# A change to a kernel

A Trainium2 kernel in Tile. Each change is traced through the code before it is run; then its result is given, and at the end why.

## The inputs

From the reference program:

~~~python
kernel_name = 'mk_cond_resid_d2_seqx_r8_66e575'
~~~

The reference program's inputs, by name, type and shape:

~~~text
x: float32 [8, 128, 512]
itok_B_0_15: int32 [8]
itok_Bx16_0_63: int32 [8, 16]
itok_B_207_1644: int32 [8]
L0_cond_weight: float32 [16, 512, 512]
L1_cond_Wq: float32 [4096, 512]
L1_cond_Wk: float32 [1024, 512]
L1_cond_Wv: float32 [1024, 512]
L1_cond_Wo: float32 [512, 4096]
L1_cond_q_norm_w: float32 [128]
L1_cond_k_norm_w: float32 [128]
L1_cond_k_cache: float32 [64, 32, 8, 128]
L1_cond_v_cache: float32 [64, 32, 8, 128]
~~~

## The kernel

This version passes the check below. Parts that the changes do not touch are left out, as marked.

~~~python
import math
from contextlib import ExitStack
import numpy as np
import concourse.bass as bass
import concourse.tile as tile
from concourse import mybir
from concourse.masks import make_identity
from concourse._compat import with_exitstack
FP = mybir.dt.float32
I32 = mybir.dt.int32
AF = mybir.ActivationFunctionType
ALU = mybir.AluOpType
AX = mybir.AxisListType
PSUM = bass.MemoryType.PSUM
P = 128
B = 8
S = 128
HID = 512
KC = HID // P
D = 128
HQ, HK = 32, 8
REP = HQ // HK
PAGES, PSIZE, NPP = 64, 32, 16
L = NPP * PSIZE
LC = L // P
LA = L + S
Q4 = P // 4
NC = LA // P
QK = LA // 4
NADAPT = 16
G = 4
GK = HK // G
GQ = HQ // G
THETA = 10000.0
EPS = 1e-6
SCALE = 1.0 / float(np.sqrt(D))
FAR = 1e30
# ... lines 38 to 40 left out
ROUND = 1.5 * 2**23
PI_BELOW = 3.1415925
# ... lines 43 to 61 left out
):
    nc = tc.nc
    H2 = D // 2
    GW = GK * D
    def pool(name, bufs=1, **kw):
        return ctx.enter_context(tc.tile_pool(name=name, bufs=bufs, **kw))
# ... lines 68 to 70 left out
    facing = pool("facing", 2)
    lora = pool("lora")
    cache = pool("cache")
    values_p = pool("values", 2)
    news = pool("news", 3)
    work = pool("work")
    probs = pool("probs", 3)
    turned = pool("turned", 2)
    pts = pool("pts")
    small = pool("small", 2)
    xch = pool("xch", 3, space=bass.MemoryType.DRAM)
    ps_sc = pool("ps_sc", 2, space=PSUM)
    ps_mm = pool("ps_mm", 4, space=PSUM)
    ctx.enter_context(tc.manual_schedule())
    ids_i = const.tile([P, B], I32, name="ids_i")
    nc.sync.dma_start(out=ids_i, in_=adapter_ids.partition_broadcast(P))
    acc = [const.tile([P, HID], FP, name=f"acc_{b}") for b in range(B)]
    x1T = [const.tile([P, KC, S], FP, name=f"x1T_{b}") for b in range(B)]
    def load_x(b, eng=None):
        (eng or nc.sync).dma_start(out=acc[b], in_=x[b])
    load_x(0, nc.scalar)
    len_i = const.tile([P, B], I32, name="len_i")
    nc.scalar.dma_start(out=len_i, in_=seqlens.partition_broadcast(P))
    ivf = const.tile([P, H2], FP, name="ivf")
    nc.scalar.dma_start(out=ivf, in_=inv_freq.partition_broadcast(P))
    def weight_rows(kind, g, n, m=1):
        if kind == "kv":
            src = wk if n < 2 else wv
            lo = g * GW + (n % 2) * P
            return src[lo : lo + m * P, :]
        if kind in ("q0", "q1"):
            lo = (g * GQ + 4 * int(kind[1])) * D + n * P
            return wq[lo : lo + m * P, :]
        half = int(kind[1])
        lo = (g * GQ + 4 * half) * D
        return wo[n * P : (n + m) * P, lo : lo + 4 * D]
    raw = {}
    first = {}
    for kind, pl, tag in (("kv", turned, "tp"), ("lora", turned, "tp"), ("q0", pts, "pT")):
        t = pl.tile([P, 4, REP, QK], FP, tag=tag, name=f"raw_{kind}")
        first[kind] = t.rearrange("p a r k -> p (a r k)")[:, 0 : 4 * HID]
    t = wts.tile([P, 4, 4, 4, Q4], FP, tag="o1", name="raw_q1")
    first["q1"] = t.rearrange("p n b c j -> p (n b c j)")
    def load_first(kind, n, m, eng):
        eng.dma_start(
            out=first[kind][:, n * 512 : (n + m) * 512].rearrange("p (n i) -> p n i", n=m),
            in_=weight_rows(kind, 0, n, m).rearrange("(n p) i -> p n i", p=P),
        )
        for k in range(n, n + m):
            raw[kind, 0, k] = first[kind][:, k * 512 : (k + 1) * 512]
    load_first("kv", 0, 2, nc.sync)
    load_first("kv", 2, 2, nc.scalar)
    bt_i = work.tile([P, 4, S], I32, tag="oT0", name="bt_i")
    bt_i = bt_i.rearrange("p a s -> p (a s)")[:, 0 : 4 * B * LC].rearrange("p (c q) -> p c q", q=4)
    nc.scalar.dma_start(
        out=bt_i.rearrange("p c q -> p (c q)"),
        in_=block_table.rearrange("b n -> (b n)").partition_broadcast(P),
    )
    wn = const.tile([P, 2, D], FP, name="wn")
    nc.scalar.dma_start(out=wn[:, 0, :], in_=q_norm_w.partition_broadcast(P))
    nc.scalar.dma_start(out=wn[:, 1, :], in_=k_norm_w.partition_broadcast(P))
    par = const.tile([P, 1], I32, name="par")
    nc.gpsimd.iota(par, pattern=[[0, 1]], base=0, channel_multiplier=1)
    ident = const.tile([P, P], FP, name="ident")
    make_identity(nc, ident)
    inner = const.tile([P, 1], FP, name="inner")
    quad = const.tile([P, 1], FP, name="quad")
    for a in range(4):
        rows = slice(Q4 * a, Q4 * a + Q4)
        nc.gpsimd.iota(
            inner[rows, :],
            pattern=[[0, 1]],
            base=0,
            channel_multiplier=1,
            allow_small_or_imprecise_dtypes=True,
        )
        nc.gpsimd.memset(quad[rows, :], float(a))
    key_no = const.tile([P, 4, LC, Q4], FP, name="key_no")
    nc.gpsimd.iota(
        key_no,
        pattern=[[1, 4], [P, LC], [4, Q4]],
        base=0,
        channel_multiplier=0,
        allow_small_or_imprecise_dtypes=True,
    )
    mhalf = const.tile([P, GQ + GK], FP, name="mhalf")
    nc.gpsimd.memset(mhalf, -0.5)
    masks = [const.tile([P, 4, NC, Q4], FP, name=f"mask_{n}") for n in range(2)]
    for m in masks:
        nc.gpsimd.memset(m[:, :, LC, :], 0.0)
    lora_ix = const.tile([P, B], I32, name="lora_ix")
    nc.vector.scalar_tensor_tensor(
        out=lora_ix,
        in0=ids_i,
        scalar=float(HID // 4),
        in1=par.to_broadcast([P, B]),
        op0=ALU.mult,
        op1=ALU.add,
    )
    lora_rows = lora_w.rearrange("m (p j) i -> (m p) (j i)", j=4)
    lraw = {}
    def gather_lora(b, dst=None):
        if dst is None:
            dst = lora.tile([P, 4, REP, QK], FP, tag="raw", name=f"lraw_{b}")
            dst = dst.rearrange("p a r k -> p (a r k)")[:, 0 : 4 * HID]
        lraw[b] = dst
        nc.gpsimd.indirect_dma_start(
            out=dst,
            out_offset=None,
            in_=lora_rows,
            in_offset=bass.IndirectOffsetOnAxis(ap=lora_ix[:, b : b + 1], axis=0),
        )
    steps = [(g, b) for g in range(G) for b in range(B)]
    last = len(steps) - 1
    TR = 0.11
    turns_at = {}
    def at(i, s, early, f, n=4):
        turns_at.setdefault((i + s // 8, s % 8), []).append((early, n * TR, f))
    for i, (g, b) in enumerate(steps):
        if i == 0:
            at(i, 1, True, lambda: turn_x1(1))
            at(i, 3, False, lambda: turn_q(0, 1))
            at(i, 7, False, lambda: turn_q(1, 0))
            for n, h in enumerate((5, 6, 6, 7)):
                at(i, h, False, lambda n=n: turn_weights(("o0", 0, n)))
            for n, h in enumerate((7, 8, 9, 10)):
                at(i, h, False, lambda n=n: turn_weights(("o1", 0, n)))
        if i == last:
            at(i - 1, 6, False, lambda: turn_q(last, 0))
            at(i, 2, True, lambda: turn_q(last, 1))
        at(i, 2, True, lambda i=i: turn_k(i, 1), 1)
        if i < last:
            at(i, 6 if i else 7, False, lambda i=i: turn_k(i + 1, 0), 1)
        if g == 0 and b + 2 < B:
            at(i, 0, True, lambda b=b: turn_x(b + 2))
            for c in range(KC):
                at(i, c if i else c + 2, False, lambda b=b, c=c: turn_lora(b + 2, c))
            at(i, 8, True, lambda b=b: turn_x1(b + 2))
    for turns in turns_at.values():
        turns.sort(key=lambda t: not t[0])
    turns_of, turn_when, reads_at = [], {}, {}
    def read_at(slot, key):
        reads_at.setdefault(slot, []).append(key)
    for g in range(1, G):
        before = 8 * B * (g - 1)
        for k, kind in enumerate(("kv", "q0", "q1")):
            for n in range(4):
                turn_when[before + 9 + 3 * (4 * k + n)] = len(turns_of)
                turns_of.append((kind, g, n))
                h = (2, 3, 5)[k]
                read_at(before + 8 * (B - 2) + h + n, (kind, g, n))
        for k, kind in enumerate(("o0", "o1")):
            for n in range(4):
                turn_when[before + 46 + 3 * (4 * k + n)] = len(turns_of)
                turns_of.append((kind, g, n))
                read_at(8 * (B * g + 1) + k + n, (kind, g, n))
    loaded = [0]
    def load_next(eng=nc.scalar):
        if loaded[0] < len(turns_of):
            key = turns_of[loaded[0]]
            loaded[0] += 1
            t = stage.tile([P, 512], FP, tag="st", name="st_{}_{}_{}".format(*key))
            eng.dma_start(out=t, in_=weight_rows(*key))
            raw[key] = t
    gather_lora(0, first["lora"])
    load_first("q0", 0, 4, nc.gpsimd)
    gather_lora(1)
    def more_loads():
        nc.vector.memset(first["q1"][:, 0:1], 0.0)
        load_first("q1", 0, 4, nc.sync)
        load_x(1)
        load_x(2)
        for k in range(2):
            for n in range(4):
                t = (acc, x1T)[k][B - 4 + n]
                raw[f"o{k}", 0, n] = t if k == 0 else t.rearrange("p c s -> p (c s)")
                nc.sync.dma_start(out=raw[f"o{k}", 0, n], in_=weight_rows(f"o{k}", 0, n))
    val_ix = const.tile([P, G, B * LC], I32, name="val_ix")
    key_ix = const.tile([P, G, B * LC], I32, name="key_ix")
    def row_numbers():
        sel = const.tile([P, 3], FP, name="sel")
        for k in range(3):
            nc.vector.tensor_scalar(sel[:, k : k + 1], inner, 8.0 * (k + 1), None, ALU.is_ge)
        sk = const.tile([P, 1], FP, name="sk")
        nc.vector.scalar_tensor_tensor(
            out=sk, in0=inner, scalar=4.0, in1=quad, op0=ALU.mult, op1=ALU.add
        )
        for k in range(3):
            nc.vector.scalar_tensor_tensor(
                out=sk, in0=sel[:, k : k + 1], scalar=-32.0, in1=sk, op0=ALU.mult, op1=ALU.add
            )
        nc.vector.tensor_scalar(sk, sk, float(G), None, ALU.mult)
        sv = const.tile([P, 1], FP, name="sv")
        nc.vector.tensor_scalar(sv, inner, float(G), None, ALU.mult)
        temp = work.tile([P, GK, D], FP, tag="k", name="pages").rearrange("p h d -> p (h d)")
        bt_f = temp[:, 0 : 4 * B * LC].rearrange("p (c q) -> p c q", q=4)
        page = temp[:, 4 * B * LC : 5 * B * LC]
        step = temp[:, 5 * B * LC : 6 * B * LC]
        nc.vector.tensor_copy(bt_f, bt_i)
        nc.vector.tensor_copy(page, bt_f[:, :, 0])
        for k in range(3):
            nc.vector.tensor_tensor(step, bt_f[:, :, k + 1], bt_f[:, :, k], ALU.subtract)
            nc.vector.scalar_tensor_tensor(
                out=page, in0=step, scalar=sel[:, k : k + 1], in1=page, op0=ALU.mult, op1=ALU.add
            )
        nc.vector.scalar_tensor_tensor(
            out=key_ix[:, 0, :],
            in0=page,
            scalar=float(PSIZE * G),
            in1=sk.to_broadcast([P, B * LC]),
            op0=ALU.mult,
            op1=ALU.add,
        )
        for r in range(4):
            rows = slice(32 * r, 32 * r + 32)
            nc.vector.scalar_tensor_tensor(
                out=val_ix[rows, 0, :],
                in0=bt_f[rows, :, r],
                scalar=float(PSIZE * G),
                in1=sv[rows, :].to_broadcast([32, B * LC]),
                op0=ALU.mult,
                op1=ALU.add,
            )
        for g in range(1, G):
            nc.vector.tensor_scalar(key_ix[:, g, :], key_ix[:, 0, :], float(g), None, ALU.add)
            nc.vector.tensor_scalar(val_ix[:, g, :], val_ix[:, 0, :], float(g), None, ALU.add)
    CW = const.tile([P, 2, B, D], FP, name="CW")
    SW = const.tile([P, 2, B, D], FP, name="SW")
    len_f = const.tile([P, B], FP, name="len_f")
    rope = {}
    def table_set(func):
        nc.scalar.activation(rope["one"], rope["one"], func)
    rope["one"] = const.tile([P, 1], FP, name="one")
    nc.gpsimd.memset(rope["one"], 0.0)
    def rope_angles():
        nc.vector.tensor_copy(len_f, len_i)
        par_f = const.tile([P, 1], FP, name="par_f")
        nc.vector.tensor_copy(par_f, par)
        pos = const.tile([P, B], FP, name="pos")
        nc.vector.tensor_scalar(pos, len_f, par_f, None, ALU.add)
        def temp(tag):
            t = work.tile([P, 4, D], FP, tag=tag, name=f"rope_{tag}")
            return t.rearrange("p h (u d) -> p (h u) d", u=2)
        ang, turns, sin, cos = temp("q0"), temp("q1"), temp("tq0"), temp("sw")
        nc.vector.tensor_tensor(
            ang,
            pos.unsqueeze(2).to_broadcast([P, B, H2]),
            ivf.unsqueeze(1).to_broadcast([P, B, H2]),
            ALU.mult,
        )
        nc.vector.tensor_scalar(turns, ang, 1.0 / (2 * math.pi), ROUND, ALU.mult, ALU.add)
        nc.vector.tensor_scalar(turns, turns, ROUND, None, ALU.subtract)
        for part in (TWO_PI_1, TWO_PI_2, TWO_PI_3):
            nc.vector.scalar_tensor_tensor(
                out=ang, in0=turns, scalar=-part, in1=ang, op0=ALU.mult, op1=ALU.add
            )
        nc.vector.tensor_scalar(ang, ang, PI_BELOW, -PI_BELOW, ALU.min, ALU.max)
        nc.scalar.activation(sin, ang, AF.Sin)
        nc.scalar.activation(cos, ang, AF.Abs)
        rope["sin"], rope["cos"] = sin, cos
    def rope_cos():
        cos = rope["cos"]
        nc.vector.tensor_scalar(cos, cos, -1.0, math.pi / 2, ALU.mult, ALU.add)
        nc.scalar.activation(cos, cos, AF.Sin)
        table_set(AF.Exp)
    def rope_table(n):
        sin, cos = rope["sin"], rope["cos"]
        if n == 0:
            nc.vector.tensor_scalar(wn[:, 0, :], wn[:, 0, :], -SCALE, None, ALU.mult)
        w1 = wn[:, n, 0:H2].unsqueeze(1).to_broadcast([P, B, H2])
        w2 = wn[:, n, H2:D].unsqueeze(1).to_broadcast([P, B, H2])
        nc.vector.tensor_tensor(SW[:, n, :, H2:D], sin, w1, ALU.mult)
        nc.vector.scalar_tensor_tensor(
            out=SW[:, n, :, 0:H2], in0=sin, scalar=-1.0, in1=w2, op0=ALU.mult, op1=ALU.mult
        )
        nc.vector.tensor_tensor(CW[:, n, :, 0:H2], cos, w1, ALU.mult)
        nc.vector.tensor_tensor(CW[:, n, :, H2:D], cos, w2, ALU.mult)
    pending, later, to_write = [], [], []
    UNIT = 0.86
    def transposed(name, blocks, dsts, copy=None, spare=False):
        if spare:
            t = ps_sc.tile([P, 1024], FP, tag="sc", name=name)[:, 0:HID]
        else:
            t = ps_mm.tile([P, HID], FP, tag="mm", name=name)
        t = t.rearrange("p (c n) -> p c n", c=4)
        for j, blk in enumerate(blocks):
            nc.tensor.transpose(t[:, j, :], blk, ident)
        for dst, lo, n in dsts:
            (copy or nc.scalar.copy)(dst, t[:, lo : lo + n, :])
    def chunks(ap):
        return [ap[:, c * P : (c + 1) * P] for c in range(KC)]
    wT = {}
    def turn_weights(key, copy=nc.scalar.copy):
        kind, a, n = key
        if n == 0:
            wT[kind] = wts.tile([P, 4, 4, 4, Q4], FP, tag=kind, name=f"w_{kind}_{a}")
        t = ps_mm.tile([P, HID], FP, tag="mm", name="wt_{}_{}_{}".format(*key))
        rows = raw.pop(key)
        for c in range(KC):
            nc.tensor.transpose(t[:, c * P : (c + 1) * P], rows[:, c * P : (c + 1) * P], ident)
        copy(
            wT[kind][:, n, :, :, :].rearrange("p b c j -> p c b j"),
            t.rearrange("p (c b j) -> p c b j", c=4, b=4),
        )
    def weights_of(kind, c):
        return wT[kind].rearrange("p n b c j -> p (n b) c j")[:, :, c, :]
    w_dram = {}
    def send_weights(kind, a, n):
        t = facing.tile([P, 4, 4, Q4], FP, tag="tw", name=f"tw_{kind}_{a}_{n}")
        nc.vector.transpose(t, raw.pop((kind, a, n)).rearrange("p (c i a) -> p a c i", c=4, a=4))
        if n == 0:
            w_dram[kind, a] = xch.tile([4, 4, P, 4 * Q4], FP, tag=f"xw_{kind}", name=f"xw_{kind}_{a}")
        return lambda: nc.scalar.dma_start(
            out=w_dram[kind, a][n].rearrange("b (i a) x -> (b i) (a x)", a=4),
            in_=t.rearrange("p a c j -> p (a c j)"),
        )
    def receive_weights(kind, a, n):
        if n == 0:
            wT[kind] = wts.tile([P, 4, 4, 4, Q4], FP, tag=kind, name=f"w_{kind}_{a}")
        nc.scalar.dma_start(
            out=wT[kind][:, n, :, :, :].rearrange("p b c j -> p b (c j)"),
            in_=w_dram[kind, a][n].rearrange("b p x -> p b x"),
        )
    def turn_lora(b, c, copy=None, spare=False):
        if c == 0:
            wT["lora"] = lora.tile([P, KC, 4, P], FP, tag="wT", name=f"wT_{b}")
        rows = lraw[b].rearrange("p (j i) -> p j i", j=4)
        transposed(
            f"lw_{b}_{c}",
            [rows[:, j, c * P : (c + 1) * P] for j in range(4)],
            [(wT["lora"][:, c, :, :], 0, 4)],
            copy,
            spare,
        )
    def turn_x(b, copy=None):
        transposed(f"x_{b}", chunks(acc[b]), [(x1T[b], 0, 4)], copy)
    def turn_x1(b, copy=None):
        transposed(f"x1_{b}", chunks(acc[b]), [(x1T[b], 0, 4)], copy)
    def group(name, pieces, after):
        y = [None]
        def piece(k, operands):
            if k == 0:
                if len(pending) > 1:
                    run(pending)
                y[0] = ps_mm.tile([P, HID], FP, tag="mm", name=name)
            lhsT, rhs = operands()
            nc.tensor.matmul(y[0], lhsT=lhsT, rhs=rhs, start=(k == 0), stop=(k == len(pieces) - 1))
            if k == len(pieces) - 1:
                after(y[0])
        return [(UNIT, lambda k=k, o=o: piece(k, o)) for k, o in enumerate(pieces)]
    def add_to_acc(b, store=False):
        def after(y):
            def add():
                nc.vector.tensor_tensor(acc[b], y, acc[b], ALU.add)
                if store:
                    nc.sync.dma_start(out=out[b], in_=acc[b])
            pending.append(add)
        return after
    def lora_y(b):
        def after(y):
            def add():
                a = acc[b].rearrange("s (p j) -> s j p", j=4)
                nc.vector.tensor_tensor(a, y.rearrange("s (j p) -> s j p", j=4), a, ALU.add)
            pending.append(add)
        return group(
            f"y_{b}",
            [
                lambda c=c: (x1T[b][:, c, :], wT["lora"][:, c, :, :].rearrange("k j p -> k (j p)"))
                for c in range(KC)
            ],
            after,
        )
    k_rows = k_cache.rearrange("n s (g h) d -> (n s g) (h d)", g=G)
    v_rows = v_cache.rearrange("n s (g h) d -> (n s g) (h d)", g=G)
    class Step:
        def __init__(self):
            self.kT, self.qT, self.q, self.pT, self.oT = {}, {}, {}, {}, {}
            self.scaled = set()
    st = [Step() for _ in steps]
    def gather(i, dst, src, rows, c):
        g, b = steps[i]
        at = b * LC + c
        nc.gpsimd.indirect_dma_start(
            out=dst[:, c, :],
            out_offset=None,
            in_=src,
            in_offset=bass.IndirectOffsetOnAxis(ap=rows[:, g, at : at + 1], axis=0),
        )
    def gather_k(i, c):
        s = st[i]
        if c == 0:
            s.kc = cache.tile([P, LC, GW], FP, tag="kc", name=f"kc_{i}")
        gather(i, s.kc, k_rows, key_ix, c)
    def gather_v(i, c):
        s = st[i]
        if c == 0:
            s.vc = values_p.tile([P, LC, GW], FP, tag="vc", name=f"vc_{i}")
        gather(i, s.vc, v_rows, val_ix, c)
    def make_mask(i):
        b = steps[i][1]
        nc.vector.tensor_scalar(
            masks[i % 2][:, :, 0:LC, :], key_no, len_f[:, b : b + 1], FAR, ALU.is_ge, ALU.mult
        )
    by_pe = {(0, 0), (0, 1), (1, 0), (last, 0), (last, 1)}
    def rotate(i, y, dst, ss, table, n, between=None):
# ... lines 476 to 478 left out
        sq = work.tile([P, D], FP, tag="sq", name=f"sq_{i}_{table}")
# ... lines 480 to 483 left out
        sw = work.tile([P, 4, D], FP, tag="sw", name=f"sw_{i}_{table}")
# ... lines 485 to 488 left out
        elif turned_order:
            cw = work.tile([P, 4, D], FP, tag=f"tq{n}", name=f"cw_{i}_{n}")
# ... lines 491 to 511 left out
    def norm_scales(i, n, width):
        s = st[i]
        ss = s.ss[n]
        rs = small.tile([P, 6], FP, tag=f"rs{n}", name=f"rs_{i}_{n}")
        nc.gpsimd.tensor_scalar(ss[:, 0:width], ss[:, 0:width], EPS, 1.0, ALU.add, ALU.mult)
        nc.gpsimd.tensor_tensor(rs[:, 0:width], ss[:, 0:width], mhalf[:, 0:width], ALU.pow)
        def rest():
            for h in range(4):
                q = s.q[n][:, h, :]
                nc.scalar.activation(q, q, AF.Identity, scale=rs[:, h : h + 1])
            if n == 0:
                for j in range(GK):
                    nc.vector.tensor_scalar(
                        s.k[:, j, :], s.k[:, j, :], rs[:, 4 + j : 5 + j], None, ALU.mult
                    )
            s.scaled.add(n)
            if (i, n) not in by_pe:
                later.append(lambda: send_q(i, n))
        pending.append(rest)
    def project(i, what):
        g, b = steps[i]
        s = st[i]
        def after_kv(y):
            s.k = work.tile([P, GK, D], FP, tag="k", name=f"k_{i}")
            s.vn = news.tile([P, GW], FP, tag="vn", name=f"vn_{i}")
            s.ss = [
                small.tile([P, 6], FP, tag=f"ss{n}", name=f"ss_{i}_{n}") for n in range(2)
            ]
            def rest():
                nc.scalar.copy(s.vn, y[:, GW : 2 * GW])
                rotate(i, y, s.k, s.ss[0][:, 4:6], 1, 0)
            pending.append(rest)
        def after_q(n):
            def after(y):
                s.q[n] = work.tile([P, 4, D], FP, tag=f"q{n}", name=f"q_{i}_{n}")
                def rest():
                    rotate(
                        i,
                        y,
                        s.q[n],
                        s.ss[n][:, 0:4],
                        0,
                        n,
                        lambda: norm_scales(i, n, 6 if n == 0 else 4),
                    )
                pending.append(rest)
            return after
        after = after_kv if what == "kv" else after_q(int(what[1]))
        return group(
            f"pj_{i}_{what}",
            [lambda c=c: (x1T[b][:, c, :], weights_of(what, c)) for c in range(KC)],
            after,
        )
    def turn_kc(i, j, copy=None):
        s = st[i]
        s.kT[j] = work.tile([P, 4, NC, Q4], FP, tag=f"kT{j}", name=f"kT_{i}_{j}")
        t = ps_mm.tile([P, HID], FP, tag="mm", name=f"kct_{i}_{j}")
        t = t.rearrange("d (c a i) -> d c a i", c=LC, a=4)
        for c in range(LC):
            nc.tensor.transpose(
                t[:, c, :, :].rearrange("d a i -> d (a i)"), s.kc[:, c, j * D : (j + 1) * D], ident
            )
        (copy or nc.scalar.copy)(s.kT[j][:, :, 0:LC, :].rearrange("d a c i -> d c a i"), t)
    def turn_k(i, j, copy=None):
        s = st[i]
        t = ps_mm.tile([P, HID], FP, tag="mm", name=f"kt_{i}_{j}")
        t = t[:, 0:P].rearrange("d (i a) -> d i a", a=4)
        nc.tensor.transpose(t.rearrange("d i a -> d (i a)"), s.k[:, j, :], ident)
        (copy or nc.scalar.copy)(s.kT[j][:, :, LC, :].rearrange("d a i -> d i a"), t)
    def turn_q(i, n, copy=None):
        s = st[i]
        assert n in s.scaled
        s.qT[n] = work.tile([P, 4, 4, Q4], FP, tag=f"qT{n}", name=f"qT_{i}_{n}")
        t = ps_mm.tile([P, HID], FP, tag="mm", name=f"qt_{i}_{n}")
        for h in range(4):
            nc.tensor.transpose(t[:, h * S : (h + 1) * S], s.q[n][:, h, :], ident)
        (copy or nc.scalar.copy)(
            s.qT[n].rearrange("d b h q -> d h b q"), t.rearrange("d (h b q) -> d h b q", h=4, b=4)
        )
    to_read = []
    def send_k(i):
        s = st[i]
        tk = work.tile([P, 4, GK, LC * Q4], FP, tag="tk", name=f"tk_{i}")
# ... lines 595 to 599 left out
        s.xk = xch.tile([4, P, GK, LC * Q4], FP, tag="xk", name=f"xk_{i}")
# ... lines 601 to 604 left out
    def receive_k(i, j):
        s = st[i]
        s.kT[j] = work.tile([P, 4, NC, Q4], FP, tag=f"kT{j}", name=f"kT_{i}_{j}")
        nc.sync.dma_start(
            out=s.kT[j][:, :, 0:LC, :].rearrange("d b c k -> d b (c k)"),
            in_=s.xk[:, :, j, :].rearrange("b d x -> d b x"),
        )
    def send_q(i, n):
        s = st[i]
        tq = work.tile([P, 4, 4, Q4], FP, tag=f"tq{n}", name=f"tq_{i}_{n}")
        nc.vector.transpose(tq, s.q[n].rearrange("p h (a d) -> p a h d", a=4))
        xq = xch.tile([4, P, 4, Q4], FP, tag=f"xq{n}", name=f"xq_{i}_{n}")
        nc.sync.dma_start(
            out=xq.rearrange("b (i a) h q -> (b i) (a h q)", a=4),
            in_=tq.rearrange("p a h q -> p (a h q)"),
        )
        def receive():
            s.qT[n] = work.tile([P, 4, 4, Q4], FP, tag=f"qT{n}", name=f"qT_{i}_{n}")
            nc.sync.dma_start(
                out=s.qT[n].rearrange("d b h q -> d b (h q)"),
                in_=xq.rearrange("b d h q -> d b (h q)"),
            )
        to_read.append((now[0], receive))
    now = [0]
    def values(i, j):
        s = st[i]
        def operands(c):
            pT = s.pT[j].rearrange("p b r (c q) -> p c (b r) q", c=NC)
            v = s.vc[:, c, :] if c < LC else s.vn
            return v[:, j * D : (j + 1) * D], pT[:, c, :, :]
        def after(o):
            s.oT[j] = work.tile([P, REP, S], FP, tag=f"oT{j}", name=f"oT_{i}_{j}")
            pending.append(lambda: nc.scalar.copy(s.oT[j].rearrange("p h s -> p (h s)"), o))
        return group(f"o_{i}_{j}", [lambda c=c: operands(c) for c in range(NC)], after)
    def output(i):
        g, b = steps[i]
        s = st[i]
        return group(
            f"out_{i}",
            [
                lambda h=h: (s.oT[h // 4][:, h % 4, :], weights_of(f"o{h // 4}", h % 4))
                for h in range(GQ)
            ],
            add_to_acc(b, g == G - 1),
        )
    class Unit:
        pass
    def turn_p(u, r):
        if r == 0:
            u.tp = turned.tile([P, 4, REP, QK], FP, tag="tp", name=f"tp_{u.i}_{u.j}")
        nc.vector.transpose(u.tp[:, :, r, :], u.p.pop(r).rearrange("q (a k) -> q a k", a=4))
    def turn_p_pe(u, r):
        if r == 0:
            u.pT = turned.tile([P, 4, REP, QK], FP, tag="tp", name=f"pT_{u.i}_{u.j}")
            st[u.i].pT[u.j] = u.pT
        t = ps_sc.tile([P, 1024], FP, tag="sc", name=f"pt_{u.i}_{r}")
        p = u.p.pop(r)
        for c in range(NC):
            nc.tensor.transpose(t[:, c * P : (c + 1) * P], p[:, c * P : (c + 1) * P], ident)
        nc.scalar.copy(
            u.pT[:, :, r, :].rearrange("p b (c q) -> p c b q", c=NC),
            t[:, 0:LA].rearrange("p (c b q) -> p c b q", c=NC, b=4),
        )
    def send(u):
        u.scr = xch.tile([4, P, REP * QK], FP, tag="xp", name=f"xp_{u.i}_{u.j}")
        nc.sync.dma_start(
            out=u.scr.rearrange("b (i a) x -> (b i) (a x)", a=4),
            in_=u.tp.rearrange("p a r k -> p (a r k)"),
        )
    def receive(u):
        pl, tag = (lora, "raw") if u.j and u.i >= B - 3 else (pts, "pT")
        pT = pl.tile([P, 4, REP, QK], FP, tag=tag, name=f"pT_{u.i}_{u.j}")
        nc.sync.dma_start(
            out=pT.rearrange("p b r k -> p b (r k)"), in_=u.scr.rearrange("b p x -> p b x")
        )
        st[u.i].pT[u.j] = pT
    def run(queue):
        calls = list(queue)
        queue.clear()
        for f in calls:
            f()
    both = [0]
    def either(dst, src):
        both[0] += 1
        if both[0] % 2:
            nc.scalar.copy(dst, src)
        else:
            nc.vector.tensor_copy(dst, src)
    def flush(pieces=()):
        for _, f in pieces:
            f()
        while pending:
            run(pending)
    on_act, on_vec = nc.scalar.copy, nc.vector.tensor_copy
    table_set(AF.Sin)
    rope_angles()
    more_loads()
    row_numbers()
    turn_x(0, on_act)
    for n in range(4):
        turn_weights(("kv", 0, n), on_act)
    rope_cos()
    rope_table(1)
    for c in range(LC):
        gather_k(0, c)
    for c in range(LC):
        gather_v(0, c)
    for c in range(KC):
        turn_lora(0, c, on_act)
    for _, f in lora_y(0):
        f()
    for n in range(4):
        turn_weights(("q0", 0, n), on_act)
    flush()
    turn_x1(0, on_vec)
    rope_table(0)
    for n in range(2):
        turn_weights(("q1", 0, n), on_act)
    for what in ("kv", "q0"):
        for _, f in project(0, what):
            f()
        run(pending)
    for n in range(2, 4):
        turn_weights(("q1", 0, n), on_act)
    turn_x(1, on_act)
    for c in range(KC):
        turn_lora(1, c, on_act if c < 2 else on_vec, True)
    for j in range(GK):
        turn_kc(0, j, on_vec)
    run(pending)
    for c in range(LC):
        gather_k(1, c)
    gather_lora(2)
    for _, f in lora_y(1):
        f()
    for _ in range(3):
        load_next()
    turn_q(0, 0, on_act)
    turn_k(0, 0, on_act)
    run(pending)
    make_mask(0)
    make_mask(0)
    prev = None
    for i, (g, b) in enumerate(steps):
        s = st[i]
        main = []
        if i == 0:
            main += project(0, "q1")
        early = i >= B - 2
        if i and not early:
            main += values(i - 1, 0)
        if i < last:
            main += project(i + 1, "kv") + project(i + 1, "q0")
        if early:
            main += values(i - 1, 0)
        if i == last:
            main += output(i - 2)
        if g == 0 and b + 2 < B and i:
            main += lora_y(b + 2)
        if i and not early:
            main += values(i - 1, 1)
        if i < last:
            main += project(i + 1, "q1")
        if early:
            main += values(i - 1, 1)
        if i == 0:
            main += lora_y(2)
        if i and i != last - 1:
            main += output(i - 1)
        unit = None
        for h in range(8):
            j, r = h // 4, h % 4
            if r == 0:
                unit = Unit()
                unit.i, unit.j, unit.p = i, j, {}
                unit.mn, unit.sm, unit.rc = (
                    small.tile([P, REP], FP, tag=t, name=f"{t}_{i}_{j}") for t in ("mn", "sm", "rc")
                )
            sc = ps_sc.tile([P, 1024], FP, tag="sc", name=f"sc_{i}_{h}")
            for lo, hi in ((0, L), (L, LA)):
                nc.tensor.matmul(
                    sc[:, lo:hi],
                    lhsT=s.qT[j][:, r, :, :].rearrange("d h q -> d (h q)"),
                    rhs=s.kT[j].rearrange("d a c i -> d (a c i)")[:, lo:hi],
                    start=True,
                    stop=True,
                )
            p = probs.tile([P, LA], FP, tag="p", name=f"p_{i}_{h}")
            unit.p[r] = p
            one = slice(r, r + 1)
            nc.vector.tensor_tensor_reduce(
                out=p,
# ... lines 797 to 834 left out
            if h == (1 if i else 3) and i < last:
                send_k(i + 1)
            if h == 4 and i < last:
                receive_k(i + 1, 0)
            ahead = sum(c for k in range(h + 1, 8) for _, c, _ in turns_at.get((i, k), []))
            mine = sum(t[1] for t in turns)
            share = (sum(c for c, _ in main) + ahead + mine) / (8 - h) - mine
            took = 0.0
            while main and (h == 7 or took + main[0][0] / 2 <= share):
                cost, f = main.pop(0)
                f()
                took += cost
            for early, _, f in turns:
                if not early:
                    f()
            if i == last and h > 4:
                turn_p_pe(*prev)
            nc.vector.reciprocal(unit.rc[:, one], unit.sm[:, one])
            q = p
            if i == last and j == 1:
                unit.p[r] = probs.tile([P, LA], FP, tag="p", name=f"pk_{h}")
                p = p.rearrange("q (a c i) -> q a c i", a=4, c=NC)
                q = unit.p[r].rearrange("q (c i a) -> q a c i", a=4, c=NC)
            nc.gpsimd.tensor_scalar(q, p, unit.rc[:, one], 1.0, ALU.mult, ALU.mult)
            prev = (unit, r)
            if i < last:
                k = h - 2 if i else h - 4
                if k in (0, 1) and i + 1 < last:
                    gather_k(i + 2, 2 * k)
                    gather_k(i + 2, 2 * k + 1)
                if h in (5, 6):
                    gather_v(i + 1, 2 * h - 10)
                    gather_v(i + 1, 2 * h - 9)
                if h == 6:
                    pending.append(lambda i=i: make_mask(i + 1))
            if g == 0 and h == 6 and b + 3 < B:
                load_x(b + 3)
                gather_lora(b + 3)
            if 8 * i + h - 1 in turn_when:
                load_next()
    run(pending)
    pieces = output(last)
    for part in (values(last, 0), pieces[0:4], values(last, 1), pieces[4:]):
        for _, f in part:
            f()
        run(pending)
        if prev is not None:
            turn_p_pe(*prev)
            prev = None
_INS = [
    "x",
# ... lines 886 to 898 left out
_OUT = ((B, S, HID), "float32")
def _inv_freq():
    e = np.arange(0, D, 2, dtype=np.float32) / np.float32(D)
    power = np.power(THETA, e.astype(np.float64)).astype(np.float32)
    return np.float32(1.0) / power
def kernel(**inputs):
# ... lines 905 to 909 left out
    args = [
        nc.dram_tensor(name, a.shape, mybir.dt.from_np(a.dtype), kind="ExternalInput").ap()
# ... lines 912 to 914 left out
    args.append(
        nc.dram_tensor("out_0_dram", shape, mybir.dt.from_np(np.dtype(dtype)), kind="ExternalOutput").ap()
# ... lines 917 to 922 left out
~~~

## The check

Each version is built for the chip and then run in the instruction-level simulator with its race detector on. The run must end, and the outputs must be finite and agree with the reference within bounds. A version can fail by a data race, a semaphore race, a deadlock, NaN or inf, wrong values, a read of memory that it has not written, or a refusal by the build. The simulator fills memory that was never written with NaN and refuses most reads of bytes that still belong to an earlier tile. Tile gives a tile its slot at its first write; tiles of one tag take their slots in the order in which the code first writes them, while other ready work may be reordered; a deadlock over slots is found when the kernel is built.

## Change 1, to the kernel above

~~~diff
--- before.py
+++ after.py
@@ -83,7 +83,6 @@
     ps_mm = pool("ps_mm", 4, space=PSUM)
     ctx.enter_context(tc.manual_schedule())
     ids_i = const.tile([P, B], I32, name="ids_i")
-    nc.sync.dma_start(out=ids_i, in_=adapter_ids.partition_broadcast(P))
     acc = [const.tile([P, HID], FP, name=f"acc_{b}") for b in range(B)]
     x1T = [const.tile([P, KC, S], FP, name=f"x1T_{b}") for b in range(B)]
     def load_x(b, eng=None):
@@ -118,8 +117,37 @@
         )
         for k in range(n, n + m):
             raw[kind, 0, k] = first[kind][:, k * 512 : (k + 1) * 512]
+    lraw = {}
+    def load_lora(b, dst):
+        n = nc.values_load(
+            adapter_ids.unsqueeze(0)[:, b : b + 1],
+            engines=[mybir.EngineType.SP],
+            min_val=0,
+            max_val=NADAPT - 1,
+            skip_runtime_bounds_check_because="an adapter's number is below the number of adapters",
+        )
+        lraw[b] = dst
+        nc.sync.dma_start(
+            out=dst.rearrange("p (j i) -> p j i", j=4),
+            in_=lora_w[bass.ds(n, 1), :, :].rearrange("m (p j) i -> p (m j) i", j=4),
+        )
+    def lora_tile(b):
+        t = lora.tile([P, 4, REP, QK], FP, tag="raw", name=f"lraw_{b}")
+        return t.rearrange("p a r k -> p (a r k)")[:, 0 : 4 * HID]
+    load_lora(0, first["lora"])
     load_first("kv", 0, 2, nc.sync)
     load_first("kv", 2, 2, nc.scalar)
+    load_first("q0", 0, 4, nc.sync)
+    load_x(1)
+    load_lora(1, lora_tile(1))
+    load_first("q1", 0, 4, nc.sync)
+    load_x(2)
+    for k in range(2):
+        for n in range(4):
+            t = (acc, x1T)[k][B - 4 + n]
+            raw[f"o{k}", 0, n] = t if k == 0 else t.rearrange("p c s -> p (c s)")
+            nc.sync.dma_start(out=raw[f"o{k}", 0, n], in_=weight_rows(f"o{k}", 0, n))
+    nc.scalar.dma_start(out=ids_i, in_=adapter_ids.partition_broadcast(P))
     bt_i = work.tile([P, 4, S], I32, tag="oT0", name="bt_i")
     bt_i = bt_i.rearrange("p a s -> p (a s)")[:, 0 : 4 * B * LC].rearrange("p (c q) -> p c q", q=4)
     nc.scalar.dma_start(
@@ -127,8 +155,6 @@
         in_=block_table.rearrange("b n -> (b n)").partition_broadcast(P),
     )
     wn = const.tile([P, 2, D], FP, name="wn")
-    nc.scalar.dma_start(out=wn[:, 0, :], in_=q_norm_w.partition_broadcast(P))
-    nc.scalar.dma_start(out=wn[:, 1, :], in_=k_norm_w.partition_broadcast(P))
     par = const.tile([P, 1], I32, name="par")
     nc.gpsimd.iota(par, pattern=[[0, 1]], base=0, channel_multiplier=1)
     ident = const.tile([P, P], FP, name="ident")
@@ -158,24 +184,14 @@
     masks = [const.tile([P, 4, NC, Q4], FP, name=f"mask_{n}") for n in range(2)]
     for m in masks:
         nc.gpsimd.memset(m[:, :, LC, :], 0.0)
+    nc.gpsimd.dma_start(out=wn[:, 1, :], in_=k_norm_w.partition_broadcast(P))
+    nc.gpsimd.dma_start(out=wn[:, 0, :], in_=q_norm_w.partition_broadcast(P))
     lora_ix = const.tile([P, B], I32, name="lora_ix")
-    nc.vector.scalar_tensor_tensor(
-        out=lora_ix,
-        in0=ids_i,
-        scalar=float(HID // 4),
-        in1=par.to_broadcast([P, B]),
-        op0=ALU.mult,
-        op1=ALU.add,
-    )
     lora_rows = lora_w.rearrange("m (p j) i -> (m p) (j i)", j=4)
-    lraw = {}
-    def gather_lora(b, dst=None):
-        if dst is None:
-            dst = lora.tile([P, 4, REP, QK], FP, tag="raw", name=f"lraw_{b}")
-            dst = dst.rearrange("p a r k -> p (a r k)")[:, 0 : 4 * HID]
-        lraw[b] = dst
+    def gather_lora(b):
+        lraw[b] = lora_tile(b)
         nc.gpsimd.indirect_dma_start(
-            out=dst,
+            out=lraw[b],
             out_offset=None,
             in_=lora_rows,
             in_offset=bass.IndirectOffsetOnAxis(ap=lora_ix[:, b : b + 1], axis=0),
@@ -205,7 +221,7 @@
             at(i, 0, True, lambda b=b: turn_x(b + 2))
             for c in range(KC):
                 at(i, c if i else c + 2, False, lambda b=b, c=c: turn_lora(b + 2, c))
-            at(i, 8, True, lambda b=b: turn_x1(b + 2))
+            at(i, 8 if i else 9, True, lambda b=b: turn_x1(b + 2))
     for turns in turns_at.values():
         turns.sort(key=lambda t: not t[0])
     turns_of, turn_when, reads_at = [], {}, {}
@@ -215,15 +231,14 @@
         before = 8 * B * (g - 1)
         for k, kind in enumerate(("kv", "q0", "q1")):
             for n in range(4):
-                turn_when[before + 9 + 3 * (4 * k + n)] = len(turns_of)
+                turn_when[before + 9 + 5 * (4 * k + n) // 2] = len(turns_of)
                 turns_of.append((kind, g, n))
-                h = (2, 3, 5)[k]
-                read_at(before + 8 * (B - 2) + h + n, (kind, g, n))
-        for k, kind in enumerate(("o0", "o1")):
-            for n in range(4):
-                turn_when[before + 46 + 3 * (4 * k + n)] = len(turns_of)
-                turns_of.append((kind, g, n))
-                read_at(8 * (B * g + 1) + k + n, (kind, g, n))
+                read_at(before + 8 * (B - 2) + (2, 4, 7)[k] + n, (kind, g, n))
+        for n, slot in enumerate((39, 42, 45, 62, 64, 66, 68, 70)):
+            key = (f"o{n // 4}", g, n % 4)
+            turn_when[before + slot] = len(turns_of)
+            turns_of.append(key)
+            read_at(8 * (B * g + 1) + n - n // 4 * 2, key)
     loaded = [0]
     def load_next(eng=nc.scalar):
         if loaded[0] < len(turns_of):
@@ -232,22 +247,10 @@
             t = stage.tile([P, 512], FP, tag="st", name="st_{}_{}_{}".format(*key))
             eng.dma_start(out=t, in_=weight_rows(*key))
             raw[key] = t
-    gather_lora(0, first["lora"])
-    load_first("q0", 0, 4, nc.gpsimd)
-    gather_lora(1)
-    def more_loads():
-        nc.vector.memset(first["q1"][:, 0:1], 0.0)
-        load_first("q1", 0, 4, nc.sync)
-        load_x(1)
-        load_x(2)
-        for k in range(2):
-            for n in range(4):
-                t = (acc, x1T)[k][B - 4 + n]
-                raw[f"o{k}", 0, n] = t if k == 0 else t.rearrange("p c s -> p (c s)")
-                nc.sync.dma_start(out=raw[f"o{k}", 0, n], in_=weight_rows(f"o{k}", 0, n))
     val_ix = const.tile([P, G, B * LC], I32, name="val_ix")
     key_ix = const.tile([P, G, B * LC], I32, name="key_ix")
-    def row_numbers():
+    rows_of = {}
+    def row_parts():
         sel = const.tile([P, 3], FP, name="sel")
         for k in range(3):
             nc.vector.tensor_scalar(sel[:, k : k + 1], inner, 8.0 * (k + 1), None, ALU.is_ge)
@@ -262,38 +265,29 @@
         nc.vector.tensor_scalar(sk, sk, float(G), None, ALU.mult)
         sv = const.tile([P, 1], FP, name="sv")
         nc.vector.tensor_scalar(sv, inner, float(G), None, ALU.mult)
-        temp = work.tile([P, GK, D], FP, tag="k", name="pages").rearrange("p h d -> p (h d)")
+        temp = work.tile([P, 4, S], FP, tag="oT1", name="pages").rearrange("p h d -> p (h d)")
         bt_f = temp[:, 0 : 4 * B * LC].rearrange("p (c q) -> p c q", q=4)
-        page = temp[:, 4 * B * LC : 5 * B * LC]
-        step = temp[:, 5 * B * LC : 6 * B * LC]
+        rows_of.update(sel=sel, sk=sk, sv=sv, bt_f=bt_f)
+        for k, name in enumerate(("key", "step", "val")):
+            rows_of[name] = temp[:, (4 + k) * B * LC : (5 + k) * B * LC]
+    def row_numbers():
+        sel, sk, sv, bt_f = (rows_of[n] for n in ("sel", "sk", "sv", "bt_f"))
+        key, step, val = (rows_of[n] for n in ("key", "step", "val"))
         nc.vector.tensor_copy(bt_f, bt_i)
-        nc.vector.tensor_copy(page, bt_f[:, :, 0])
         for k in range(3):
-            nc.vector.tensor_tensor(step, bt_f[:, :, k + 1], bt_f[:, :, k], ALU.subtract)
-            nc.vector.scalar_tensor_tensor(
-                out=page, in0=step, scalar=sel[:, k : k + 1], in1=page, op0=ALU.mult, op1=ALU.add
-            )
-        nc.vector.scalar_tensor_tensor(
-            out=key_ix[:, 0, :],
-            in0=page,
-            scalar=float(PSIZE * G),
-            in1=sk.to_broadcast([P, B * LC]),
-            op0=ALU.mult,
-            op1=ALU.add,
-        )
+            nc.gpsimd.tensor_tensor(step, bt_f[:, :, k + 1], bt_f[:, :, k], ALU.subtract)
+            nc.gpsimd.tensor_scalar(step, step, sel[:, k : k + 1], 1.0, ALU.mult, ALU.mult)
+            nc.gpsimd.tensor_tensor(key, key if k else bt_f[:, :, 0], step, ALU.add)
+        nc.gpsimd.tensor_scalar(key, key, float(PSIZE * G), sk, ALU.mult, ALU.add)
         for r in range(4):
             rows = slice(32 * r, 32 * r + 32)
-            nc.vector.scalar_tensor_tensor(
-                out=val_ix[rows, 0, :],
-                in0=bt_f[rows, :, r],
-                scalar=float(PSIZE * G),
-                in1=sv[rows, :].to_broadcast([32, B * LC]),
-                op0=ALU.mult,
-                op1=ALU.add,
-            )
-        for g in range(1, G):
-            nc.vector.tensor_scalar(key_ix[:, g, :], key_ix[:, 0, :], float(g), None, ALU.add)
-            nc.vector.tensor_scalar(val_ix[:, g, :], val_ix[:, 0, :], float(g), None, ALU.add)
+            nc.gpsimd.tensor_scalar(
+                val[rows, :], bt_f[rows, :, r], float(PSIZE * G), sv[rows, :], ALU.mult, ALU.add
+            )
+    def row_tables(groups):
+        for g in groups:
+            nc.vector.tensor_scalar(key_ix[:, g, :], rows_of["key"], float(g), None, ALU.add)
+            nc.vector.tensor_scalar(val_ix[:, g, :], rows_of["val"], float(g), None, ALU.add)
     CW = const.tile([P, 2, B, D], FP, name="CW")
     SW = const.tile([P, 2, B, D], FP, name="SW")
     len_f = const.tile([P, B], FP, name="len_f")
@@ -406,24 +400,27 @@
         transposed(f"x_{b}", chunks(acc[b]), [(x1T[b], 0, 4)], copy)
     def turn_x1(b, copy=None):
         transposed(f"x1_{b}", chunks(acc[b]), [(x1T[b], 0, 4)], copy)
-    def group(name, pieces, after):
+    def group(name, pieces, after, width=HID):
         y = [None]
         def piece(k, operands):
             if k == 0:
                 if len(pending) > 1:
                     run(pending)
-                y[0] = ps_mm.tile([P, HID], FP, tag="mm", name=name)
+                y[0] = ps_mm.tile([P, HID], FP, tag="mm", name=name)[:, 0:width]
             lhsT, rhs = operands()
             nc.tensor.matmul(y[0], lhsT=lhsT, rhs=rhs, start=(k == 0), stop=(k == len(pieces) - 1))
             if k == len(pieces) - 1:
                 after(y[0])
         return [(UNIT, lambda k=k, o=o: piece(k, o)) for k, o in enumerate(pieces)]
-    def add_to_acc(b, store=False):
+    def add_to_acc(b, store=False, half=None):
+        cols = slice(0, HID) if half is None else slice(256 * half, 256 * half + 256)
         def after(y):
             def add():
-                nc.vector.tensor_tensor(acc[b], y, acc[b], ALU.add)
+                nc.vector.tensor_tensor(acc[b][:, cols], y, acc[b][:, cols], ALU.add)
                 if store:
-                    nc.sync.dma_start(out=out[b], in_=acc[b])
+                    (nc.scalar if half else nc.sync).dma_start(
+                        out=out[b][:, cols], in_=acc[b][:, cols]
+                    )
             pending.append(add)
         return after
     def lora_y(b):
@@ -626,7 +623,7 @@
             )
         to_read.append((now[0], receive))
     now = [0]
-    def values(i, j):
+    def values(i, j, at_once=False):
         s = st[i]
         def operands(c):
             pT = s.pT[j].rearrange("p b r (c q) -> p c (b r) q", c=NC)
@@ -634,18 +631,25 @@
             return v[:, j * D : (j + 1) * D], pT[:, c, :, :]
         def after(o):
             s.oT[j] = work.tile([P, REP, S], FP, tag=f"oT{j}", name=f"oT_{i}_{j}")
-            pending.append(lambda: nc.scalar.copy(s.oT[j].rearrange("p h s -> p (h s)"), o))
+            def copy():
+                nc.scalar.copy(s.oT[j].rearrange("p h s -> p (h s)"), o)
+            if at_once:
+                copy()
+            else:
+                pending.append(copy)
         return group(f"o_{i}_{j}", [lambda c=c: operands(c) for c in range(NC)], after)
-    def output(i):
+    def output(i, half=None):
         g, b = steps[i]
         s = st[i]
+        cols = slice(0, 16) if half is None else slice(8 * half, 8 * half + 8)
         return group(
             f"out_{i}",
             [
-                lambda h=h: (s.oT[h // 4][:, h % 4, :], weights_of(f"o{h // 4}", h % 4))
+                lambda h=h: (s.oT[h // 4][:, h % 4, :], weights_of(f"o{h // 4}", h % 4)[:, cols, :])
                 for h in range(GQ)
             ],
-            add_to_acc(b, g == G - 1),
+            add_to_acc(b, g == G - 1, half),
+            HID if half is None else HID // 2,
         )
     class Unit:
         pass
@@ -696,27 +700,30 @@
         while pending:
             run(pending)
     on_act, on_vec = nc.scalar.copy, nc.vector.tensor_copy
+    row_parts()
     table_set(AF.Sin)
+    turn_x(0, on_act)
+    for c in range(KC):
+        turn_lora(0, c, on_act)
+    for n in range(2):
+        turn_weights(("kv", 0, n), on_act)
+    row_numbers()
     rope_angles()
-    more_loads()
-    row_numbers()
-    turn_x(0, on_act)
-    for n in range(4):
-        turn_weights(("kv", 0, n), on_act)
-    rope_cos()
-    rope_table(1)
+    row_tables((0,))
     for c in range(LC):
         gather_k(0, c)
     for c in range(LC):
         gather_v(0, c)
-    for c in range(KC):
-        turn_lora(0, c, on_act)
+    rope_cos()
     for _, f in lora_y(0):
         f()
+    for n in range(2, 4):
+        turn_weights(("kv", 0, n), on_act)
     for n in range(4):
         turn_weights(("q0", 0, n), on_act)
     flush()
     turn_x1(0, on_vec)
+    rope_table(1)
     rope_table(0)
     for n in range(2):
         turn_weights(("q1", 0, n), on_act)
@@ -732,6 +739,15 @@
     for j in range(GK):
         turn_kc(0, j, on_vec)
     run(pending)
+    row_tables(range(1, G))
+    nc.vector.scalar_tensor_tensor(
+        out=lora_ix,
+        in0=ids_i,
+        scalar=float(HID // 4),
+        in1=par.to_broadcast([P, B]),
+        op0=ALU.mult,
+        op1=ALU.add,
+    )
     for c in range(LC):
         gather_k(1, c)
     gather_lora(2)
@@ -742,7 +758,6 @@
     turn_q(0, 0, on_act)
     turn_k(0, 0, on_act)
     run(pending)
-    make_mask(0)
     make_mask(0)
     prev = None
     for i, (g, b) in enumerate(steps):
@@ -765,11 +780,14 @@
             main += values(i - 1, 1)
         if i < last:
             main += project(i + 1, "q1")
-        if early:
+        if early and i < last:
             main += values(i - 1, 1)
         if i == 0:
             main += lora_y(2)
-        if i and i != last - 1:
+        if i == last:
+            pieces = output(i - 1)
+            main += pieces[:3] + values(i - 1, 1, True) + pieces[3:]
+        elif i and i != last - 1:
             main += output(i - 1)
         unit = None
         for h in range(8):
@@ -858,13 +876,12 @@
             nc.gpsimd.tensor_scalar(q, p, unit.rc[:, one], 1.0, ALU.mult, ALU.mult)
             prev = (unit, r)
             if i < last:
-                k = h - 2 if i else h - 4
-                if k in (0, 1) and i + 1 < last:
-                    gather_k(i + 2, 2 * k)
-                    gather_k(i + 2, 2 * k + 1)
-                if h in (5, 6):
-                    gather_v(i + 1, 2 * h - 10)
-                    gather_v(i + 1, 2 * h - 9)
+                if i + 1 < last and h in ((3, 5) if i else (4, 5)):
+                    c = 0 if h < 5 else 2
+                    gather_k(i + 2, c)
+                    gather_k(i + 2, c + 1)
+                for c in {6: (0, 1), 7: (2, 3)}.get(h, ()) if i else (range(LC) if h == 7 else ()):
+                    gather_v(i + 1, c)
                 if h == 6:
                     pending.append(lambda i=i: make_mask(i + 1))
             if g == 0 and h == 6 and b + 3 < B:
@@ -873,8 +890,9 @@
             if 8 * i + h - 1 in turn_when:
                 load_next()
     run(pending)
-    pieces = output(last)
-    for part in (values(last, 0), pieces[0:4], values(last, 1), pieces[4:]):
+    halves = [output(last, half) for half in range(2)]
+    both = halves[0][0:4] + halves[1][0:4]
+    for part in (values(last, 0), both, values(last, 1), halves[0][4:], halves[1][4:]):
         for _, f in part:
             f()
         run(pending)
~~~

### Trace

1. The diff in order.
 - `ids_i` load moves from sync to scalar.
 - New `load_lora` (SP register load, dynamic slice of `lora_w`) and `lora_tile` (tag `raw`). The first loads of lora 0 and 1, q0, q1, x1, x2 and the o weights move to the head of the sync queue; `more_loads` goes.
 - `wn` loads move to gpsimd; the `lora_ix` computation moves to just before `gather_lora(2)`.
 - `turn_x1(2)` goes from slot 8 to slot 9.
 - `turn_when` and `reads_at` get new slots.
 - `row_numbers` splits in three; its temp goes from tag `k` to `oT1`, and its arithmetic mostly to gpsimd.
 - `group` gets a width, `add_to_acc` and `output` a half, `values` an `at_once`.
 - Prologue order changes; one of two `make_mask(0)` calls goes.
 - Last-step main order, `gather_k`/`gather_v` slots and the tail in halves change.

2. `load_lora`. `adapter_ids.unsqueeze(0)[:, b : b + 1]` is a one-element read with b = 0 or 1. `lora_w[bass.ds(n, 1), :, :].rearrange("m (p j) i -> p (m j) i", j=4)` gives [128, 4, 512] with m of size 1; `dst` viewed as "p (j i)" is [128, 4, 512]. Row 4p+j of adapter n lands at block j, the same layout as the gather through "(m p) (j i)". The DMA is plain, fp32 to fp32, from SP, which the Trainium skill's DMA page allows for HWDGE. The bound n ≤ 15 keeps it inside `lora_w`. Whether the register load accepts a DRAM source is a builder matter that the Trainium skill does not settle; nothing printed contradicts it.

3. Do the early sync loads wait on something later? Destinations are `first["lora"]` and `first["kv"]` (tag `tp`, 2 slots), `first["q0"]` (`pT`), `first["q1"]` (`o1`), `raw` slot, `acc[1]`, `acc[2]`, `acc[4..7]`, `x1T[4..7]`. Lora is now written before kv, but both fit the two `tp` slots. None of these slots has an earlier owner, so none waits. `lraw_1` is read by `turn_lora(1, c)` before `gather_lora(2)` writes the next `raw` tile.

4. `ids_i` is written by the scalar DMA and read by the later `scalar_tensor_tensor` before `gather_lora(2)`, the first user of `lora_ix`. Lora 0 and 1 no longer need it. Both halves of `wn` are written before `rope_table(1)` and `rope_table(0)`.

5. Row numbers. `B * LC` = 32; `bt_f` takes columns 0:128, key 128:160, step 160:192, val 192:224, inside 512. k = 0 writes key = bt0 + sel0·(bt1−bt0), then k = 1, 2 add on, so no column is read before a write. Then key·128 + sk; val·128 + sv per 32 partitions, four ranges covering 128. Values stay in the thousands, exact in fp32. All operands are SBUF, legal for gpsimd; `row_tables` converts on vector for g = 0 and later 1..3, with +g as before. The Pool core hazard (a read of another core's partitions) is closed: Tile adds the waits.

6. Does tag `oT1` clash? `pages` is last read by `row_tables(range(1, G))`, before the loop. The first `oT_0_1` is written in step 1. `bt_i` in `oT0` is last read by the copy to `bt_f`. Closed.

7. Rope. `sin` sits in tag `tq0`, `cos` in `sw`, `ang` and `turns` in `q0`, `q1`. Between `rope_angles` and `rope_table` come only turns, gathers, `lora_y(0)` and `flush`, whose pending list holds just the lora add. `project(0, "kv")`, whose `rotate` writes `sw`, comes after `rope_table(0)`. No slot is asked for while its older tile has an unissued reader. `table_set(AF.Exp)` is still inside `rope_cos`, before any exp.

8. `turn_x1(2)` now in slot (1,1), early. It must precede `project(2, "kv")`. Step 1 main: 5+4+4+4+5+4+8 = 34 pieces, 29.24; turns of that step cost about 4.18, of which slot 0 has 1.32. Share of h = 0 is 33.42/8 − 1.32 = 2.86, so three pieces run, all of `values(0, 0)`. Project starts at piece 5, after slot (1,1)'s early turns. The lora add of b = 2 has one slot more than before to be issued. `turn_x1(2)` still lands ahead of its reader.

9. Weight slots. 9 + 5m//2 for m = 0..11 gives 9, 11, 14, 16, 19, 21, 24, 26, 29, 31, 34, 36; then 39, 42, 45, 62, 64, 66, 68, 70; the next group starts at 73. No key repeats, so none of the 20 is lost. Reads: kv 50–53, q0 52–55, q1 55–58. Are old weights still in use? In step b = 6 (slots 48–55) main is 4+4+5+4+5+8 = 30 pieces, 3 to 4 per slot: old kv is done by h = 1, q0 by about h = 2, q1 (pieces 13–16) by about h = 5. Reads at h = 2, 4, 7 follow. New q1 is first wanted at piece 13 of step b = 7, around slot 59 or 60, after 58. The o keys are received at 72–75 and 74–77; output pieces start at 22, about slot 77 or 78, and the o1 ones at 26. The last send is at slot 70, its receive at 77. `load_next` still fires one slot after each turn. The tightest gap between turns is now 2 slots with `facing` of two tiles; when the returned store is called is in left-out lines.

10. Gathers. `gather_k(i + 2)` at h = 3 and 5 follows `send_k(i + 1)` at h = 1, which reads the single `kc` slot; in step 0, h = 4, 5 follow h = 3. c is 0,1 then 2,3. `gather_v(i + 1)` reuses the slot of `vc_{i-1}`; at h = 6, 7 it is later than the old 5, 6, and its readers in `values(i - 1, 1)` are earlier pieces. Step 0 issues all four at h = 7. Readers of `vc_{i+1}` come in step i+2.

11. Last step. main: values(30,0) 5, output(29) 8, pieces[:3] 3, values(30,1) 5, pieces[3:] 5. The first 13 pieces and the total of 26 are the old ones, so slot shares up to there do not move. At piece 13 (k = 0) pending holds at least output(29)'s add; if the `oT0` copy is still queued, the length is 2 and `run(pending)` issues it before `operands()`. So `oT_30_0` exists. Is `oT_30_1` there for h = 4? `at_once` copies it inside `after`, at piece 20, and h = 4 is piece 22. Its `oT1` slot's old readers, pieces 9–12, are issued. The open output group and the values group hold separate `mm` tiles, each one bank, so neither start clears the other's bits.

12. Tail. `values(last, 0)`, run copies `oT0`, then `turn_p_pe(*prev)` finishes the last head. Four pieces of each half open two `mm` banks; `values(last, 1)` takes another; at most four. `weights_of(...)[:, cols, :]` is [128, 8, 32] = 256 columns, and (n b) order with j = 32 makes half 0 columns 0:256 and half 1 256:512, matching `acc[b][:, cols]` and the store. Each store covers its own half. Pending is empty when a half's k = 0 runs.

13. `both` is rebound from `[0]` to a list of pieces, and `either` uses `both[0] += 1`. Is `either` called later? The tail's functions use `nc.scalar.copy` and the vector add. Closed by those lines.

14. Removed second `make_mask(0)`: the first writes the same bytes. The removed memset on `first["q1"]` wrote one column that the DMA overwrites. Neither is needed for values.

15. No fault stands. The riskiest access is the interleaved last step's read of `oT_30_1`, closed by `if at_once: copy()` before pieces[4]. Residual doubt lies in the register load from DRAM and left-out slot handling of the denser weight sends. A pass is forecast.

Verdict before the run: it passes the check (chance of passing: 77 in 100).

### Result

The version passed the check. It also gave the right result on a Trainium2 chip.

## Why change 1 passed

A near version deadlocked:

~~~text
DeadlockException: Deadlock detected!
Tile k_0_390 (needed by I-399, InstTensorTensor from kernel.py::488) is waiting for a slot of tag 'k' of pool 'work' (bufs=1); all of that tag's slots are held by pages_204.
Tile y_1_509 (needed by I-510, InstMatmult from kernel.py::411) is waiting for a slot of tag 'mm' of pool 'ps_mm' (bufs=4); all of that tag's slots are held by kct_0_0_466, kct_0_1_473, pj_0_kv_385, pj_0_q0_403.
If the tiles on a line above must be live at the same time, raise bufs= for their tag or give some of them another tag.
  line 936, in kernel: with tile.TileContext(nc) as tc:
~~~

From that version to this one:

~~~diff
--- before.py
+++ after.py
@@ -266,5 +266,5 @@
         sv = const.tile([P, 1], FP, name="sv")
         nc.vector.tensor_scalar(sv, inner, float(G), None, ALU.mult)
-        temp = work.tile([P, GK, D], FP, tag="k", name="pages").rearrange("p h d -> p (h d)")
+        temp = work.tile([P, 4, S], FP, tag="oT1", name="pages").rearrange("p h d -> p (h d)")
         bt_f = temp[:, 0 : 4 * B * LC].rearrange("p (c q) -> p c q", q=4)
         rows_of.update(sel=sel, sk=sk, sv=sv, bt_f=bt_f)
~~~

The easiest place to break was the lifetime of the scratch tile `pages`. This change keeps `rows_of["key"]` and `rows_of["val"]` live until `row_tables(range(1, G))`, which is issued after `project(0, "kv")` and its `run(pending)`. That projection's `rest` calls `rotate` on `s.k`, a tile of tag `k` in `work`, which has one slot.

With `pages` in tag `k`, as in the near version, `k_0` needs the slot before the last reader of `pages` has been issued. The message says so: `k_0_390`, needed by a tensor-tensor instruction, waits while `pages_204` holds the slot. The second line is likely a consequence. `y_1_509` lacks an `mm` slot because the tiles of `project(0, ...)` and the two `kct` tiles, copied out by `on_vec`, are not released behind the blocked vector work.

The passing line `temp = work.tile([P, 4, S], FP, tag="oT1", name="pages")` moves the scratch to a tag whose next tile is `oT_0_1`. That is first written in loop step 1, after every read of `pages`. In the kernel before the change, tag `k` was safe because `row_numbers` finished all its reads before `project(0, "kv")`.

The deciding rule, that a tile holds its slot until its last access is done and that under `tc.manual_schedule()` a read written behind the blocked write on the same engine cannot pass it, fits the message.

The trace in hindsight. The forecast was right. Step 6 decided it: it set the last read of `pages` before the loop and the first `oT_0_1` in step 1. It did not note that tag `k` would have failed.

Step 7 is false in "come only turns, gathers, `lora_y(0)` and `flush`": `row_tables((0,))` and `rope_cos()` are also there, neither taking a slot of `work`.

Step 10's "are earlier pieces" is false for i = 30. There `values(29, 1)` is the last five of 22 pieces, and by the printed shares two of them, one a reader of `vc_29`, are left for h = 7 when `gather_v(31, 0)` is written at h = 6. The run shows that this wait resolves.

Step 11's "pending holds at least output(29)'s add" and step 8's order of early turns rested on left-out lines, as did step 9's store timing.

The pass settles the doubt in step 2 about the register load from DRAM, and the doubt about the closer weight sends, for the build and simulator. The chip run gave the right result as well.

To carry over. When a change splits a setup routine and postpones its last reads, check that no tile of the scratch tile's single-slot tag is first written between the scratch's first write and its new last read.
